# A change to a kernel

A Trainium2 kernel in raw Bass. Each change is traced through the code before it is run; then its result is given, and at the end why.

## The inputs

The reference program's inputs, by name, type and shape:

~~~text
L0_attn_hidden_states: float32 [4, 512, 256]
L0_attn_Wq: float32 [256, 2048]
L0_attn_Wk: float32 [256, 512]
L0_attn_Wv: float32 [256, 512]
L0_attn_Wo: float32 [2048, 256]
L0_ffn_gate_w: float32 [8, 256]
L0_ffn_w_gate: float32 [8, 256, 176]
L0_ffn_w_up: float32 [8, 256, 176]
L0_ffn_w_down: float32 [8, 176, 256]
~~~

## The kernel

This version passes the check below. Parts that the changes do not touch are left out, as marked.

~~~python
from contextlib import ExitStack
import concourse.bass as bass
from concourse import mybir
F32 = mybir.dt.float32
F32R = mybir.dt.float32r
BF16 = mybir.dt.bfloat16
ALU = mybir.AluOpType
ACT = mybir.ActivationFunctionType
AX_X = mybir.AxisListType.X
P128 = 128
B, N, HID = 4, 512, 256
H, KV, D = 16, 4, 128
GQ = H // KV
C = N // P128
NG = B * KV
NU = NG * C
KT2 = HID // P128
QKV = GQ * D + 2 * D
QK = GQ * D + D
GATE_NORM = 16.0
GCLAMP = 80.0 * GATE_NORM
EPS = 1e-5
E, F = 8, 176
FT = E * F // P128
TILES = B * N // P128
NGRP = B * N // 512
NEG = -1.0e30
WJOB = KT2 * 2 * P128 + HID
assert WJOB == QKV
def later(eng, sem, value):
    if isinstance(value, int) and value <= 0:
        return
    eng.wait_ge(sem, value)
def tri(c):
    return c * (c + 1) // 2
def layer_kernel(nc, x_rows, x_cols, wqkv, wo_in, wffn, gate, rope_cos, rope_sin, cmat, cmask, csel, out):
    with ExitStack() as ctx:
        def sb(name, shape, dt):
            return ctx.enter_context(nc.sbuf_tensor(name, shape, dt))
        def pb(name, shape):
            return ctx.enter_context(nc.psum_tensor(name, shape, F32))
        def sem(name):
            return ctx.enter_context(nc.semaphore(name))
# ... lines 44 to 53 left out
        cm = sb("cm", [P128, 3 * P128 + 2], F32)
        ident = cm[:, 0:128]
        keep = cm[:, 128:256]
        gmat = cm[:, 256:384]
        halves = cm[:, 384:386]
# ... lines 59 to 74 left out
        KT_lo = sb("KT_lo", [P128, C * P128], F32R)
        qdT = sb("qdT", [P128, 2, GQ * P128], F32)
        kdT = sb("kdT", [P128, P128], F32)
        pr = sb("pr", [P128, GQ, N], F32)
        wT = sb("wT", [P128, C, GQ * P128], F32)
        am = sb("am", [P128, GQ * P128], F32)
        oT_hi = sb("oT_hi", [P128, GQ * P128], F32R)
        oT_lo = sb("oT_lo", [P128, GQ * P128], F32R)
        V = sb("V", [P128, C, D], F32)
        U = sb("U", [P128, D], F32)
# ... lines 85 to 109 left out
        rk2 = sb("rk2", [P128, 4 * E * E], F32)
        prf = pr[:, :, :].rearrange("p a b -> p (a b)")
        wTf = wT[:, :, :].rearrange("p a b -> p (a b)")
        qkvf = qkv[:, :, :].rearrange("p a b -> p (a b)")
        eqkf = eqk[:, :, :].rearrange("p a b -> p (a b)")
# ... lines 115 to 126 left out
        sg = wTf[:, 0:1024].rearrange("p (a n) -> p a n", a=2)
        lgT = qdT[:, 0, :]
        cmb = rqT[:, :].rearrange("p (a n) -> p a n", a=4)
        x2 = rpf[:, 0:1024].rearrange("p (a n) -> p a n", a=4)
        xo = prf[:, 0:1024].rearrange("p (a n) -> p a n", a=4)
        xs_hi = ring_hi[:, 0:1024].rearrange("p (c k n) -> p c k n", c=C, k=KT2)
        xs_lo = ring_lo[:, 0:1024].rearrange("p (c k n) -> p c k n", c=C, k=KT2)
        S = pb("S", [P128, 4, 512])
        PR = pb("PR", [P128, 1024])
        OA = pb("OA", [P128, 512])
        MS = pb("MS", [P128, 512])
        s_w0 = [sem("s_w0a"), sem("s_w0b")]
        s_wor = sem("s_wor")
        s_sphi, s_splo = sem("s_sphi"), sem("s_splo")
        s_job = [sem("s_job0"), sem("s_job1")]
        s_jhi, s_jlo = sem("s_jhi"), sem("s_jlo")
        s_cst, s_xin, s_zero, s_tab = (sem(n) for n in ("s_cst", "s_xin", "s_zero", "s_tab"))
        s_xr = [sem("s_xr0"), sem("s_xr1")]
        s_xhs, s_xls = sem("s_xhs"), sem("s_xls")
        s_proj, s_cp, s_mx, s_eq, s_na, s_ea, s_ln = (sem(n) for n in ("s_proj", "s_cp", "s_mx", "s_eq", "s_na", "s_ea", "s_ln"))
        s_re, s_gl, s_rt, s_rp = (sem(n) for n in ("s_re", "s_gl", "s_rt", "s_rp"))
        s_g, s_gc, s_eg, s_qd = (sem(n) for n in ("s_g", "s_gc", "s_eg", "s_qd"))
        s_trq, s_trd, s_trk, s_rqT, s_rql, s_qdT, s_kT = (sem(n) for n in ("s_trq", "s_trd", "s_trk", "s_rqT", "s_rql", "s_qdT", "s_kT"))
        s_sc, s_nm, s_exp, s_rl, s_pn = (sem(n) for n in ("s_sc", "s_nm", "s_exp", "s_rl", "s_pn"))
        s_at, s_am, s_pt, s_wta, s_wtd = (sem(n) for n in ("s_at", "s_am", "s_pt", "s_wta", "s_wtd"))
        s_v, s_o, s_kv, s_kvr, s_U, s_oT, s_oTl, s_op, s_acc = (sem(n) for n in ("s_v", "s_o", "s_kv", "s_kvr", "s_U", "s_oT", "s_oTl", "s_op", "s_acc"))
        s_bn, s_ve, s_rs = ([None] + [sem(f"{n}{i}") for i in (1, 2)] for n in ("s_bn", "s_ve", "s_rs"))
        s_x1, s_x1a = sem("s_x1"), sem("s_x1a")
        s_t1, s_xhi, s_xlo, s_lgt, s_lgs, s_lg = (sem(n) for n in ("s_t1", "s_xhi", "s_xlo", "s_lgt", "s_lgs", "s_lg"))
        s_ro, s_lx, s_pe, s_cb, s_ctt, s_ct = (sem(n) for n in ("s_ro", "s_lx", "s_pe", "s_cb", "s_ctt", "s_ct"))
        s_gu, s_bc, s_sg, s_m, s_h, s_hhi, s_hlo, s_dn = (sem(n) for n in ("s_gu", "s_bc", "s_sg", "s_m", "s_h", "s_hhi", "s_hlo", "s_dn"))
        s_x2, s_xo, s_out, s_dnt = (sem(n) for n in ("s_x2", "s_xo", "s_out", "s_dnt"))
        wv_hi = w_hi[:, :].rearrange("p (v n) -> p v n", v=KV)
        wv_lo = w_lo[:, :].rearrange("p (v n) -> p v n", v=KV)
        jobs = []
        for v in range(1, KV):
            for a in (0, WJOB):
                jobs.append((wqkv[:, v, a:a + WJOB], [(wv_hi[:, v, a:a + WJOB], wv_lo[:, v, a:a + WJOB])]))
        for a in range(H * HID // 2, H * HID, WJOB):
            b = min(a + WJOB, H * HID)
            jobs.append((wo_in[:, a:b], [(wo_hi[:, a:b], wo_lo[:, a:b])]))
        n_attn = len(jobs)
        JOBS_AT = (0, 3, 5, 7, 9)
        assert JOBS_AT[C] == n_attn
        sel_at = [(w_lo[:, FT * KT2 * 2 * P128:], 0), (oT_hi[:, :], 4), (oT_lo[:, :], 8)]
        def ffn_piece(f):
            return (wffn[:, f], [(gu_hi[:, f].rearrange("p k w c -> p (k w c)"), gu_lo[:, f].rearrange("p k w c -> p (k w c)")),
                                 (dn_hi[:, f, :], dn_lo[:, f, :])])
        def sel_piece(i):
            a, b = sel_at[i][1], min(sel_at[i][1] + 4, FT)
            return (csel[:, a * P128:b * P128], [(sel_at[i][0][:, 0:(b - a) * P128], None)])
        def sel_of(f):
            return sel_at[f // 4][0][:, (f % 4) * P128:(f % 4 + 1) * P128]
# ... lines 180 to 186 left out
        def job_stage(j):
            src = jobs[j][0]
            if len(src.shape) == 3:
                return stage[:, j % 2, 0:src.shape[1] * src.shape[2]].rearrange("p (a b) -> p a b", a=src.shape[1])
            return stage[:, j % 2, 0:src.shape[1]]
        def wq_cols(t, kv, k, a, b):
            v = t[:, :].rearrange("p (v k n) -> p v k n", v=KV, k=KT2)
            if isinstance(kv, int):
                return v[:, kv, k, a:b]
            return v[:, bass.ds(kv, 1), k, a:b].rearrange("p o n -> p (o n)")
        def kv_of(g, c):
            g2 = g + c // C
            return g2 % KV
        def tile_of(g, c):
            return ((g + c // C) // KV) * C + c % C
        def acc_tile(g, c):
            t = tile_of(g, c)
            if isinstance(t, int):
                return acc[:, t, :]
            return acc[:, bass.ds(t, 1), :].rearrange("p o n -> p (o n)")
# ... lines 207 to 209 left out
            def load_x(g, c):
                u = C * g + c
                later(sp, s_xls, u - 1)
                t = tile_of(g, c)
                cols = slice(t * P128, (t + 1) * P128) if isinstance(t, int) else bass.ds(t * P128, P128)
                sp.dma_start(xraw[:, c % 2, :, :], x_cols.rearrange("(k p) t -> p k t", p=P128)[:, :, cols]).then_inc(s_xr[c % 2], 16)
            def load_job(j):
                later(sp, s_jlo, j - 1)
                sp.dma_start(job_stage(j), jobs[j][0]).then_inc(s_job[j % 2], 16)
# ... lines 219 to 251 left out
        def _(pe):
            def project(g, c, between=None, at=3):
                u = C * g + c
                cc = c % C
                kv = kv_of(g, c)
                pe.wait_ge(s_xls, u + 1)
                later(pe, s_cp, u)
                later(pe, s_rqT, u - 1)
                if c > 2:
                    pe.wait_ge(s_rql, 3 * g + c - 2)
                later(pe, s_qdT, u - 1)
                steps = [(k, x, w) for k in range(KT2) for x, w in ((xs_hi, w_hi), (xs_hi, w_lo), (xs_lo, w_hi))]
                for i, (k, x, w) in enumerate(steps):
                    if between and i == at:
                        between()
                    for a, b in ((0, 512), (512, QKV)):
                        last = pe.matmul(PR[:, a:b], x[:, cc, k, :], wq_cols(w, kv, k, a, b),
                                         start=(i == 0), stop=(i == len(steps) - 1))
                last.then_inc(s_proj, 1)
            def gate_sums(g, c):
                u = C * g + c
                cc = c % C
                pe.wait_ge(s_gl, u + 1)
                later(pe, s_kT, 3 * u)
                if c - 2 < C - 1:
                    later(pe, s_kvr, 3 * g + c - 1)
                pe.matmul(MS[:, 0:128], gmat, gl[:, :], start=True, stop=True)
                pe.matmul(MS[:, 128:130], gl[:, :], halves, start=True, stop=True).then_inc(s_g, 1)
            def turn(g, c, has_next):
                u = C * g + c
# ... lines 282 to 285 left out
                for h in range(GQ):
                    last = pe.transpose(PR[:, h * 128:(h + 1) * 128], rp[:, par, h * 128:(h + 1) * 128], ident)
                last.then_inc(s_trq, 1)
                pe.wait_ge(s_qd, 5 * (u + 1))
                for h in range(GQ):
                    last = pe.transpose(PR[:, 512 + h * 128:512 + (h + 1) * 128], qd[:, par, h * 128:(h + 1) * 128], ident)
                last.then_inc(s_trd, 1)
                pe.wait_ge(s_gc, u + 1)
                later(pe, s_acc, u - 1)
                pe.transpose(MS[:, 0:128], rp[:, par, 512:640], ident)
                pe.transpose(MS[:, 128:256], qd[:, par, 512:640], ident).then_inc(s_trk, 1)
            def score(g, c):
                u = C * g + c
                n = P128 * (c + 1)
                later(pe, s_wta, 6 * g + tri(c - 1) if c else 6 * g)
                later(pe, s_wtd, u)
                for h in range(GQ):
                    pe.matmul(S[:, h, n - 128:n], maskb[:, 0, :], maskb[:, 1, :], start=True, stop=False, skip_group_check=True)
                pe.wait_ge(s_rqT, u + 1)
                pe.wait_ge(s_kT, 3 * u + 3)
                if c:
                    pe.wait_ge(s_rql, 3 * g + c)
                whole, split = ((rqT, k0T),), ((rq_hi, KT_hi), (rq_hi, KT_lo), (rq_lo, KT_hi))
                for h in range(GQ):
                    steps = split if c else whole
                    for i, (q, k) in enumerate(steps):
                        last = pe.matmul(S[:, h, 0:n], q[:, h * 128:(h + 1) * 128], k[:, 0:n], start=False,
                                         stop=(i == len(steps) - 1), skip_group_check=True)
                    if h % 2:
                        last.then_inc(s_sc, 1)
            def gla_matrix(g, c):
                u = C * g + c
                later(pe, s_oTl, u)
                pe.wait_ge(s_qdT, u + 1)
                pe.matmul(OA[:, :], kdT[:, :], qdT[:, c % 2, :], start=True, stop=True).then_inc(s_at, 1)
            def output(g, c):
                u = C * g + c
                kv = kv_of(g, c)
                pe.wait_ge(s_oTl, u + 1)
                steps = [(h, o, w) for h in range(GQ) for o, w in ((oT_hi, wo_hi), (oT_hi, wo_lo), (oT_lo, wo_hi))]
                for i, (h, o, w) in enumerate(steps):
                    a = (kv * GQ + h) * HID
                    r = w[:, a:a + HID] if isinstance(a, int) else w[:, bass.ds(a, HID)]
                    last = pe.matmul(MS[:, 0:HID], o[:, h * 128:(h + 1) * 128], r, start=(i == 0), stop=(i == len(steps) - 1))
                last.then_inc(s_op, 1)
            def turn_weights(g, c):
                u = C * g + c
                pe.wait_ge(s_pn, 4 * (u + 1))
                for j in range(c + 1):
                    for h in range(GQ):
                        last = pe.transpose(S[:, j, h * 128:(h + 1) * 128], pr[:, h, j * 128:(j + 1) * 128], ident)
                    last.then_inc(s_pt, 1)
            def gather(g, c, has_next, between=None):
                u = C * g + c
                pe.wait_ge(s_am, u + 1)
                if c:
                    pe.wait_ge(s_U, 3 * g + c)
                    pe.matmul(OA[:, :], U[:, :], qdT[:, c % 2, :], start=True, stop=False)
                pe.wait_ge(s_v, u + 1)
                for j in range(c + 1):
                    if between and j == 1:
                        between()
                    if j < c:
                        pe.wait_ge(s_wta, 6 * g + tri(c - 1) + j + 1)
                    else:
                        pe.wait_ge(s_wtd, u + 1)
                    last = pe.matmul(OA[:, :], V[:, j, :], wT[:, j, :], start=(c == 0 and j == 0), stop=(j == c))
                last.then_inc(s_o, 1)
                if c < C - 1:
                    pe.wait_ge(s_kT, 3 * (u + 2))
                    pe.matmul(MS[:, 384:512], qd[:, c % 2, 512:640], V[:, c, :], start=True, stop=True).then_inc(s_kv, 1)
            def step(g, c, first=False, last=False):
                n1, n2 = not (last and c >= 3), not (last and c >= 2)
                score(g, c)
                if c:
                    gla_matrix(g, c)
                if n1 and c != 1:
                    gate_sums(g, c + 1)
                if not n1:
                    turn_x1(0, 0)
                    turn_x1(0, 1)
                if n2:
                    if c == 2 and not last:
                        pe.wait_ge(s_jlo, 2 if first else n_attn)
                    if c == 0:
                        project(g, c + 2, lambda: gla_matrix(g, c), at=2)
                    elif c == 1:
                        project(g, c + 2, lambda: gate_sums(g, c + 1), at=4)
                    else:
                        project(g, c + 2)
                if n1:
                    pe.wait_ge(s_gc, C * g + c + 2)
                else:
                    pe.wait_ge(s_kvr, 3 * NG)
                if not (first and c == 0):
                    output(g - 1 if c == 0 else g, C - 1 if c == 0 else c - 1)
                turn_weights(g, c)
                if n1:
                    turn(g, c + 1, n2)
                else:
                    route(0)
                gather(g, c, n1, None if n1 else lambda: turn_logits(0))
            def side(n, k):
                return PR[:, k * 512:(k + 1) * 512] if n == 0 else OA[:, :]
            def turn_x1(n, k):
                pe.wait_ge(s_x1, 4 * (n + 1))
                if n and k == 0:
                    pe.wait_ge(s_ct, n)
                if n and k == 1:
                    pe.wait_ge(s_xlo, 2 * n + 1)
                for i in range(4):
                    last = pe.transpose(side(n, k)[:, i * 128:(i + 1) * 128], x1s[:, i, k * 128:(k + 1) * 128], ident)
                last.then_inc(s_t1, 1)
            def route(n):
                pe.wait_ge(s_xlo, 2 * n + 2)
                if n == 0:
                    pe.wait_ge(s_jlo, gate_job + 1)
                steps = [(k, w, x) for k in range(KT2) for w, x in ((gate_hi, x1T_hi), (gate_lo, x1T_hi), (gate_hi, x1T_lo))]
                for i, (k, w, x) in enumerate(steps):
                    last = pe.matmul(side(n, 0), w[:, k, :], x[:, n % 2, k, :], start=(i == 0), stop=(i == len(steps) - 1))
                last.then_inc(s_lgt, 1)
            def turn_logits(n):
                pe.wait_ge(s_lgs, n + 1)
                for i in range(4):
                    last = pe.transpose(side(n, 1)[:, i * 128:(i + 1) * 128], lgT[:, i * 128:(i + 1) * 128], ident)
                last.then_inc(s_lg, 1)
            def turn_comb(n):
                pe.wait_ge(s_cb, n + 1)
                for i in range(4):
                    last = pe.transpose(side(n, 0)[:, i * 128:(i + 1) * 128], cmb[:, i, :], ident)
                last.then_inc(s_ctt, 1)
            def gate_up(n, f):
                q0 = FT * n + f
                pe.wait_ge(s_jlo, ffn_job[f] + 1)
                pe.wait_ge(s_xlo, 2 * n + 2)
                later(pe, s_m, q0 - 1)
                steps = [(k, w, x) for k in range(KT2) for w, x in ((gu_hi, x1T_hi), (gu_lo, x1T_hi), (gu_hi, x1T_lo))]
                for q in range(2):
                    for i, (k, w, x) in enumerate(steps):
                        last = pe.matmul(S[:, 2 * q + q0 % 2, :], w[:, f, k, q, :], x[:, n % 2, k, :],
                                         start=(i == 0), stop=(i == len(steps) - 1))
                    last.then_inc(s_gu, 1)
            def spread_comb(n, f):
                pe.wait_ge(s_ct, n + 1)
                later(pe, s_h, FT * n + f)
                pe.wait_ge(s_jlo, sel_job[f // 4] + 1)
                pe.matmul(MS[:, :], sel_of(f), combT, start=True, stop=True).then_inc(s_bc, 1)
            def down(n, f):
                q0 = FT * n + f
# ... lines 435 to 438 left out
                for i in range(4):
                    t = slice(i * 128, (i + 1) * 128)
                    for j, (hh, w) in enumerate(((hT_hi, dn_hi), (hT_hi, dn_lo), (hT_lo, dn_hi))):
                        last = pe.matmul(PR[:, i * 256:(i + 1) * 256], hh[:, q0 % 2, t], w[:, f, :],
                                         start=(f == 0 and j == 0 and i % 2 == 0), stop=(f == FT - 1 and j == 2),
                                         skip_group_check=True)
                    if q0 == FT * NGRP - 1:
                        last.then_inc(s_dnt, 1)
                if q0 < FT * NGRP - 1:
                    last.then_inc(s_dn, 1)
            pe.wait_ge(s_splo, 1)
            project(0, 0, lambda: pe.wait_ge(s_splo, 2))
            pe.wait_ge(s_cst, 64)
            project(0, 1)
            gate_sums(0, 0)
            turn(0, 0, True)
            for c in range(C):
                if c == 1:
                    pe.wait_ge(s_splo, 3)
                step(0, c, first=True)
            pe.wait_ge(s_splo, 4)
            with pe.Fori(1, NG - 1) as g:
                for c in range(C):
                    step(g, c)
            for c in range(C):
                step(NG - 1, c, last=True)
            gate_up(0, 0)
            turn_comb(0)
            pe.wait_ge(s_acc, NU - 1)
            output(NG - 1, C - 1)
            gate_up(0, 1)
            pe.wait_ge(s_acc, NU)
            for n in range(NGRP):
                for f in range(FT):
# ... lines 473 to 497 left out
        def _(act):
            def o_out(g, c):
                u = C * g + c
                act.wait_ge(s_o, u + 1)
                later(act, s_op, u)
                nc.scalar.copy(oT_hi[:, :], OA[:, :]).then_inc(s_oT, 1)
            def exps(g, c):
                u = C * g + c
                n = P128 * (c + 1)
                later(act, s_pt, 10 * g + tri(c))
                for h in range(GQ):
                    if h % 2 == 0:
                        act.wait_ge(s_nm, 2 * u + 1 + h // 2)
                    nc.scalar.activation(pr[:, h, 0:n], S[:, h, 0:n], ACT.Exp, bias=nm[:, h:h + 1], scale=1.0,
                                         accum_out=ls[:, h:h + 1]).then_inc(s_exp, 1)
            def exp_gates(g, c):
                u = C * g + c
                w = P128 + 2
                act.wait_ge(s_gc, u + 1)
                par = c % 2
                nc.scalar.activation(eg[:, par, 0:w], gc[:, 0:w], ACT.Exp, scale=1.0 / GATE_NORM).then_inc(s_eg, 1)
                nc.scalar.activation(eg[:, par, 130:258], gc[:, 0:128], ACT.Exp, scale=-1.0 / GATE_NORM).then_inc(s_eg, 1)
            def copy_out(g, c):
                u = C * g + c
                act.wait_ge(s_proj, u + 1)
                later(act, s_v, u - 3)
                nc.scalar.copy(qkv[:, c % C, :], PR[:, 0:QKV]).then_inc(s_cp, 1)
            def features(g, c):
                u = C * g + c
                par = c % 2
                act.wait_ge(s_mx, u + 1)
                later(act, s_qd, 5 * (u - 1))
                later(act, s_re, u)
                for h in range(GQ + 1):
                    last = nc.scalar.activation(eqk[:, par, h * 128:(h + 1) * 128], qkv[:, c % C, h * 128:(h + 1) * 128],
                                                ACT.Exp, bias=nmx[:, h:h + 1], scale=1.0, accum_out=se[:, h:h + 1])
                last.then_inc(s_eq, 1)
            def gate_logs(g, c):
                u = C * g + c
                act.wait_ge(s_na, u + 1)
                nc.scalar.activation(eabs[:, :], nabs[:, :], ACT.Exp).then_inc(s_ea, 1)
                act.wait_ge(s_ea, u + 1)
                later(act, s_gl, u)
                nc.scalar.activation(lnp[:, :], eabs[:, :], ACT.Ln, bias=1.0).then_inc(s_ln, 1)
            def weights_out(g, c):
                u = C * g + c
                later(act, s_o, u)
                for j in range(c):
                    act.wait_ge(s_pt, 10 * g + tri(c) + j + 1)
                    nc.scalar.copy(wT[:, j, :], S[:, j, :]).then_inc(s_wta, 1)
            def q_out(g, c):
                u = C * g + c
                act.wait_ge(s_trq, u + 1)
                later(act, s_sc, 2 * u)
                nc.scalar.copy(rq_hi[:, :] if c % C else rqT[:, :], PR[:, 0:512]).then_inc(s_rqT, 1)
            def qd_out(g, c):
                u = C * g + c
                act.wait_ge(s_trd, u + 1)
                later(act, s_o, u - 1)
                nc.scalar.copy(qdT[:, c % 2, :], PR[:, 512:1024]).then_inc(s_qdT, 1)
            def step(g, c, first=False, last=False):
                n1, n2 = not (last and c >= 3), not (last and c >= 2)
                if c != 1 and not (first and c == 0):
                    o_out(g - 1 if c == 0 else g, C - 1 if c == 0 else c - 1)
                exps(g, c)
                if n1:
                    exp_gates(g, c + 1)
                if n2:
                    copy_out(g, c + 2)
                if not n1:
                    x1_hi(0, 0)
                    x1_hi(0, 1)
                if first and c:
                    act.wait_ge(s_splo, 3 if c == 1 else 4)
                weights_out(g, c)
                if n1:
                    q_out(g, c + 1)
                    qd_out(g, c + 1)
                if c == 0:
                    o_out(g, c)
                if n2:
                    features(g, c + 2)
                    gate_logs(g, c + 2)
            def side(n, k):
                return PR[:, k * 512:(k + 1) * 512] if n == 0 else OA[:, :]
            def x1_hi(n, k):
                act.wait_ge(s_t1, 2 * n + k + 1)
                nc.scalar.copy(x1T_hi[:, n % 2, k, :], side(n, k)).then_inc(s_xhi, 1)
            def logits_out(n):
                act.wait_ge(s_lgt, n + 1)
                nc.scalar.copy(lgT, side(n, 0)).then_inc(s_lgs, 1)
            def router_exp(n):
                act.wait_ge(s_lx, n + 1)
                nc.scalar.activation(pe_[:, :, :], lx[:, :, :], ACT.Exp).then_inc(s_pe, 1)
            def comb_out(n):
                act.wait_ge(s_ctt, n + 1)
                later(act, s_bc, FT * n)
                nc.scalar.copy(combT, side(n, 0)).then_inc(s_ct, 1)
            def silu(n, f):
                q0 = FT * n + f
                act.wait_ge(s_gu, 2 * q0 + 2)
                later(act, s_m, q0 - 1)
                nc.scalar.activation(sg[:, q0 % 2, :], S[:, q0 % 2, :], ACT.Silu).then_inc(s_sg, 1)
            def h_hi(n, f):
                q0 = FT * n + f
                act.wait_ge(s_h, q0 + 1)
                later(act, s_dn, q0 - 1)
                nc.scalar.copy(hT_hi[:, q0 % 2, :], hbuf[:, q0 % 2, :]).then_inc(s_hhi, 1)
            def wo_high(i):
                a = slice(i * 1024, (i + 1) * 1024)
                nc.scalar.copy(wo_hi[:, a], wTf[:, a]).then_inc(s_sphi, 1)
# ... lines 609 to 623 left out
            for c in range(C):
                step(0, c, first=True)
                if c == 0:
                    wo_high(1)
# ... lines 628 to 630 left out
            for c in range(C):
                step(NG - 1, c, last=True)
            logits_out(0)
            router_exp(0)
# ... lines 635 to 653 left out
        @block.vector
        def _(dve):
            def exp_view(t):
                return t.rearrange("p (h d) -> p h d", d=128)
            def move_v(g, c):
                u = C * g + c
                later(dve, s_o, u)
                nc.vector.tensor_copy(V[:, c, :], qkv[:, c, 640:768]).then_inc(s_v, 1)
            def o_low(g, c):
                dve.wait_ge(s_oT, C * g + c + 1)
                nc.vector.tensor_tensor(oT_lo[:, :], OA[:, :], oT_hi[:, :].bitcast(F32), ALU.subtract).then_inc(s_oTl, 1)
            def score_max(g, c, pair):
                u = C * g + c
                n = P128 * (c + 1)
                dve.wait_ge(s_sc, 2 * u + 1 + pair)
                later(dve, s_exp, 4 * u)
                nc.vector.tensor_reduce(nm[:, 2 * pair:2 * pair + 2], S[:, 2 * pair:2 * pair + 2, 0:n], AX_X, ALU.max,
                                        negate=True).then_inc(s_nm, 1)
            def mask_gla(g, c):
                u = C * g + c
                dve.wait_ge(s_at, u + 1)
                nc.vector.tensor_tensor(exp_view(am[:, :]), exp_view(OA[:, :]),
                                        keep.rearrange("p (o t) -> p o t", o=1).to_broadcast([P128, GQ, P128]),
                                        ALU.mult).then_inc(s_am, 1)
            def update_state(g, c):
                u = C * g + c
                dve.wait_ge(s_kv, 3 * g + c)
                dve.wait_ge(s_eg, 2 * (u + 1))
                if c == 1:
                    nc.vector.tensor_copy(Ut[:, :], MS[:, 384:512]).then_inc(s_kvr, 1)
                else:
                    nc.vector.tensor_tensor(Ut[:, :], MS[:, 384:512], U[:, :], ALU.add).then_inc(s_kvr, 1)
                dve.wait_ge(s_kvr, 3 * g + c)
                later(dve, s_o, u)
                nc.vector.tensor_scalar(U[:, :], Ut[:, :], eg[:, 1 - c % 2, 129:130], eg[:, c % 2, 128:129],
                                        ALU.mult, ALU.mult).then_inc(s_U, 1)
            def normalise(g, c, pair):
                u = C * g + c
                n = P128 * (c + 1)
                dve.wait_ge(s_exp, 4 * u + 2 * pair + 2)
                nc.vector.reciprocal(rl[:, 2 * pair:2 * pair + 2], ls[:, 2 * pair:2 * pair + 2]).then_inc(s_rl, 1)
                dve.wait_ge(s_rl, 2 * u + pair + 1)
                for h in (2 * pair, 2 * pair + 1):
                    nc.vector.tensor_scalar(pr[:, h, 0:n], pr[:, h, 0:n], rl[:, h:h + 1], None, ALU.mult).then_inc(s_pn, 1)
            def clamp_gates(g, c):
                u = C * g + c
                w = P128 + 2
                dve.wait_ge(s_g, u + 1)
                later(dve, s_eg, 2 * u)
                nc.vector.tensor_scalar(gc[:, 0:w], MS[:, 0:w], -GCLAMP, GCLAMP, ALU.max, ALU.min).then_inc(s_gc, 1)
            def decay(g, c):
                u = C * g + c
                par = c % 2
                dve.wait_ge(s_eg, 2 * (u + 1))
                dve.wait_ge(s_re, u + 1)
                later(dve, s_trk, u - 1)
                if (c - 2) % C < C - 1:
                    later(dve, s_kv, kv_count(g, c - 2))
                for h in range(GQ + 1):
                    e = eg[:, par, 0:128] if h < GQ else eg[:, par, 130:258]
                    nc.vector.scalar_tensor_tensor(out=qd[:, par, h * 128:(h + 1) * 128], in0=eqk[:, par, h * 128:(h + 1) * 128],
                                                   scalar=rse[:, par, h:h + 1], in1=e, op0=ALU.mult,
                                                   op1=ALU.mult).then_inc(s_qd, 1)
            def kv_count(g, c):
                return 3 * g + c + 1 if c >= 0 else 3 * g + min(c + 1, 0)
            def add_output(g, c):
                u = C * g + c
                dve.wait_ge(s_op, u + 1)
                a = acc_tile(g, c)
                nc.vector.scalar_tensor_tensor(out=a, in0=MS[:, 0:HID], scalar=0.5, in1=a, op0=ALU.mult,
                                               op1=ALU.add).then_inc(s_acc, 1)
            def prepare(g, c):
                u = C * g + c
                x = qkv[:, c % C, 0:QK]
                dve.wait_ge(s_cp, u + 1)
                later(dve, s_eq, u)
                nc.vector.tensor_reduce(nmx[:, :], exp_view(x), AX_X, ALU.max, negate=True).then_inc(s_mx, 1)
                later(dve, s_ea, u)
                k = qkv[:, c % C, 512:640]
                nc.vector.scalar_tensor_tensor(out=nabs[:, :], in0=k, scalar=-1.0, in1=k, op0=ALU.mult,
                                               op1=ALU.min).then_inc(s_na, 1)
            def add_gla(g, c):
                u = C * g + c
                dve.wait_ge(s_pt, 10 * g + tri(c) + c + 1)
                dve.wait_ge(s_am, u + 1)
                later(dve, s_o, u)
                nc.vector.tensor_tensor(wT[:, c, :], S[:, c, :], am[:, :], ALU.add).then_inc(s_wtd, 1)
            def wo_low(i):
                dve.wait_ge(s_sphi, i + 3)
                a = slice(i * 1024, (i + 1) * 1024)
                nc.vector.tensor_tensor(wo_lo[:, a], wTf[:, a], wo_hi[:, a].bitcast(F32), ALU.subtract).then_inc(s_splo, 1)
            def k_out(g, c):
                u = C * g + c
                dve.wait_ge(s_trk, u + 1)
                later(dve, s_sc, 2 * u)
                later(dve, s_at, u)
                a = slice((c % C) * 128, (c % C + 1) * 128)
                if c % C == 0:
                    nc.vector.tensor_copy(k0T[:, :], MS[:, 0:128])
                nc.vector.tensor_copy(KT_hi[:, a], MS[:, 0:128]).then_inc(s_kT, 1)
                nc.vector.tensor_copy(kdT[:, :], MS[:, 128:256]).then_inc(s_kT, 1)
                dve.wait_ge(s_kT, 3 * u + 1)
                nc.vector.tensor_tensor(KT_lo[:, a], MS[:, 0:128], KT_hi[:, a].bitcast(F32), ALU.subtract).then_inc(s_kT, 1)
            def q_low(g, c):
                u = C * g + c
                if c % C:
                    dve.wait_ge(s_rqT, u + 1)
                    nc.vector.tensor_tensor(rq_lo[:, :], PR[:, 0:512], rq_hi[:, :].bitcast(F32), ALU.subtract).then_inc(s_rql, 1)
            def log_gates(g, c):
                u = C * g + c
                par = c % 2
                dve.wait_ge(s_eq, u + 1)
                later(dve, s_qd, 5 * (u - 1))
                nc.vector.reciprocal(rse[:, par, :], se[:, :]).then_inc(s_re, 1)
                dve.wait_ge(s_ln, u + 1)
                later(dve, s_g, u)
                nc.vector.scalar_tensor_tensor(out=gl[:, :], in0=qkv[:, c % C, 512:640], scalar=0.0, in1=lnp[:, :],
                                               op0=ALU.min, op1=ALU.subtract).then_inc(s_gl, 1)
            def step(g, c, first=False, last=False):
                n1, n2 = not (last and c >= 3), not (last and c >= 2)
                if c > 1:
                    o_low(g, c - 1)
                if c:
                    update_state(g, c)
                score_max(g, c, 0)
                if c == 0 and not first:
                    o_low(g - 1, C - 1)
                score_max(g, c, 1)
                if c == 1:
                    log_gates(g, c + 1)
                if c:
                    mask_gla(g, c)
                if n1 and c == 1:
                    clamp_gates(g, c + 1)
                normalise(g, c, 0)
                move_v(g, c)
                if n1 and c != 1:
                    clamp_gates(g, c + 1)
                normalise(g, c, 1)
                if c == 0:
                    mask_gla(g, c)
                if n1:
                    decay(g, c + 1)
                else:
                    x1_lo(0, 0)
                    x1_lo(0, 1)
                if first and c == 0:
                    wo_low(0)
                else:
                    add_output(g - 1 if c == 0 else g, C - 1 if c == 0 else c - 1)
                if n2 and c:
                    prepare(g, c + 2)
                if last and c == 1:
                    norm_stats(1, 0)
                    norm_aggr(1, 0)
                if last and c == 2:
                    norm1(0)
                if first and c in (0, 2):
                    dve.wait_ge(s_splo, 4 if c else 3)
                add_gla(g, c)
                if n1:
                    k_out(g, c + 1)
                    q_low(g, c + 1)
                if c == 0:
                    prepare(g, c + 2)
                    o_low(g, c)
                if n2 and c:
                    log_gates(g, c + 2)
                if first and c == 1:
                    wo_low(1)
            def side(n, k):
                return PR[:, k * 512:(k + 1) * 512] if n == 0 else OA[:, :]
            def norm_stats(which, n):
                for i in range(4):
                    nc.vector.bn_stats(st[which][:, i, :], acc[:, 4 * n + i, :] if which == 1 else x2[:, i, :]).then_inc(s_bn[which], 1)
            def norm_aggr(which, n):
                dve.wait_ge(s_bn[which], 8 * n + 4)
                if which == 1:
                    later(dve, s_x1a, 4 * n)
                for i in range(4):
                    nc.vector.bn_aggr(mv[which][:, i, :], st[which][:, i, :]).then_inc(s_bn[which], 1)
                dve.wait_ge(s_bn[which], 8 * n + 8)
                nc.vector.tensor_scalar(ve[which][:, :], mv[which][:, :, 1], EPS, None, ALU.add).then_inc(s_ve[which], 1)
            def norm1(n):
                dve.wait_ge(s_rs[1], n + 1)
                later(dve, s_t1, 2 * n)
                for i in range(4):
                    nc.vector.tensor_scalar(x1s[:, i, :], acc[:, 4 * n + i, :], mv[1][:, i, 0:1], rstd[1][:, i:i + 1],
                                            ALU.subtract, ALU.mult).then_inc(s_x1, 1)
            def x1_lo(n, k):
                dve.wait_ge(s_xhi, 2 * n + k + 1)
                nc.vector.tensor_tensor(x1T_lo[:, n % 2, k, :], side(n, k), x1T_hi[:, n % 2, k, :].bitcast(F32),
                                        ALU.subtract).then_inc(s_xlo, 1)
            routed = [0]
            def link(ins):
                routed[0] += 1
                ins.then_inc(s_ro, 1)
                dve.wait_ge(s_ro, routed[0])
            def route_rank(n):
# ... lines 853 to 855 left out
                nc.vector.tensor_tensor(lx[:, :, :], lg[:, :, :], small[:, 0:4].rearrange("p (a o) -> p a o", o=1)
                                        .to_broadcast([P128, 4, E]), ALU.subtract).then_inc(s_lx, 1)
                me = lg[:, :, :].rearrange("p a (e o) -> p a e o", o=1).to_broadcast([P128, 4, E, E])
                you = lg[:, :, :].rearrange("p a (o e) -> p a o e", o=1).to_broadcast([P128, 4, E, E])
                r1 = rk1[:, :].rearrange("p (a e f) -> p a e f", a=4, e=E)
                r2 = rk2[:, :].rearrange("p (a e f) -> p a e f", a=4, e=E)
                link(nc.vector.tensor_tensor(r1, you, me, ALU.is_gt))
                link(nc.vector.tensor_tensor(r2, you, me, ALU.is_equal))
                link(nc.vector.tensor_tensor(r2, r2, tri8[:, :, :].rearrange("p (o e) f -> p o e f", o=1)
                                             .to_broadcast([P128, 4, E, E]), ALU.mult))
                link(nc.vector.tensor_tensor(rk1[:, :], rk1[:, :], rk2[:, :], ALU.add))
                link(nc.vector.tensor_reduce(rank[:, :, :], r1, AX_X, ALU.add))
                link(nc.vector.tensor_scalar(topm[:, :, :], rank[:, :, :], 2.0, None, ALU.is_lt))
            def route_weigh(n):
                dve.wait_ge(s_pe, n + 1)
                link(nc.vector.tensor_reduce(small[:, 4:8], pe_[:, :, :], AX_X, ALU.add))
                link(nc.vector.reciprocal(small[:, 8:12], small[:, 4:8]))
                link(nc.vector.tensor_tensor(comb[:, :, :], pe_[:, :, :], topm[:, :, :], ALU.mult))
                link(nc.vector.tensor_tensor(comb[:, :, :], comb[:, :, :], small[:, 8:12]
                                             .rearrange("p (a o) -> p a o", o=1).to_broadcast([P128, 4, E]), ALU.mult))
                link(nc.vector.tensor_copy(cmb[:, :, 0:E].bitcast(F32R), comb[:, :, :]))
                nc.vector.tensor_tensor(cmb[:, :, E:2 * E], comb[:, :, :], cmb[:, :, 0:E], ALU.subtract).then_inc(s_cb, 1)
            def multiply(n, f):
                q0 = FT * n + f
                dve.wait_ge(s_sg, q0 + 1)
                nc.vector.tensor_tensor(am[:, :], sg[:, q0 % 2, :], S[:, 2 + q0 % 2, :], ALU.mult).then_inc(s_m, 1)
                if n and f == 1:
                    add_ffn(n - 1)
                dve.wait_ge(s_m, q0 + 1)
                dve.wait_ge(s_bc, q0 + 1)
                later(dve, s_hhi, q0 - 1)
                nc.vector.tensor_tensor(hbuf[:, q0 % 2, :], am[:, :], MS[:, :], ALU.mult).then_inc(s_h, 1)
            def h_lo(n, f):
                q0 = FT * n + f
                dve.wait_ge(s_hhi, q0 + 1)
                later(dve, s_dn, q0 - 1)
                nc.vector.tensor_tensor(hT_lo[:, q0 % 2, :], hbuf[:, q0 % 2, :], hT_hi[:, q0 % 2, :].bitcast(F32),
                                        ALU.subtract).then_inc(s_hlo, 1)
            def add_ffn(n):
                dve.wait_ge(s_dn, FT * (n + 1))
                dve.wait_ge(s_x1a, 4 * n + 4)
                nc.vector.tensor_tensor(x2.rearrange("p a n -> p (a n)"), PR[:, :],
                                        acc[:, 4 * n:4 * n + 4, :].rearrange("p a n -> p (a n)"), ALU.add).then_inc(s_x2, 1)
            def norm2(n):
                dve.wait_ge(s_rs[2], n + 1)
                later(dve, s_out, 16 * n)
                for i in range(4):
                    nc.vector.tensor_scalar(xo[:, i, :], x2[:, i, :], mv[2][:, i, 0:1], rstd[2][:, i:i + 1],
                                            ALU.subtract, ALU.mult).then_inc(s_xo, 1)
            def finish_half(k):
                dve.wait_ge(s_rs[2], NGRP + k)
                for i in (2 * k, 2 * k + 1):
                    nc.vector.tensor_scalar(xo[:, i, :], x2[:, i, :], mv[2][:, i, 0:1], rstd[2][:, i:i + 1],
                                            ALU.subtract, ALU.mult).then_inc(s_xo, 1)
            nc.vector.memset(gate_hi[:, :, :].bitcast(F32), 0.0).then_inc(s_zero, 1)
            nc.vector.memset(gate_lo[:, :, :].bitcast(F32), 0.0).then_inc(s_zero, 1)
# ... lines 912 to 924 left out
            for c in range(C):
                step(0, c, first=True)
            with dve.Fori(1, NG - 1) as g:
                for c in range(C):
                    step(g, c)
            for c in range(C):
                step(NG - 1, c, last=True)
            nc.vector.memset(rqT[:, :], 0.0).then_inc(s_zero, 1)
            dve.wait_ge(s_zero, 3)
# ... lines 934 to 968 left out
            for k in range(2):
                dve.wait_ge(s_dnt, 2 * k + 2)
                nc.vector.tensor_tensor(x2[:, 2 * k:2 * k + 2, :].rearrange("p a n -> p (a n)"), PR[:, 512 * k:512 * k + 512],
                                        acc[:, 4 * n + 2 * k:4 * n + 2 * k + 2, :].rearrange("p a n -> p (a n)"),
                                        ALU.add).then_inc(s_x2, 1)
                dve.wait_ge(s_x2, n + k + 1)
                for i in (2 * k, 2 * k + 1):
# ... lines 976 to 982 left out
                nc.vector.tensor_scalar(ve[2][:, 2 * k:2 * k + 2], mv[2][:, 2 * k:2 * k + 2, 1], EPS, None,
                                        ALU.add).then_inc(s_ve[2], 1)
            finish_half(1)
        @block.gpsimd
        def _(pool):
            def rotate(g, c):
                u = C * g + c
                x4 = qkv[:, c % C, 0:QK].rearrange("p (h w d) -> p h w d", w=2, d=64)
                pool.wait_ge(s_cp, u + 1)
                later(pool, s_rp, u)
                later(pool, s_trk, u - 1)
                for t, src, to in ((cos, x4, rp[:, c % 2, :]), (sin, x4[:, :, ::-1, :], rt[:, :])):
                    tab = t[:, c % C, :].rearrange("p (o w d) -> p o w d", o=1, w=2).to_broadcast([P128, GQ + 1, 2, 64])
                    nc.gpsimd.tensor_tensor(to.rearrange("p (h w d) -> p h w d", w=2, d=64), src, tab,
                                            ALU.mult).then_inc(s_rt, 1)
                pool.wait_ge(s_rt, 2 * (u + 1))
                nc.gpsimd.tensor_tensor(rp[:, c % 2, :], rp[:, c % 2, :], rt[:, :], ALU.add).then_inc(s_rp, 1)
            def x_wait(g, c):
                u = C * g + c
                pool.wait_ge(s_xr[c % 2], 16 * (2 * g + c // 2 + 1))
                later(pool, s_proj, u - 3)
            def x_split(g, c):
                u = C * g + c
                hi, lo, raw = xs_hi[:, c % C, :, :], xs_lo[:, c % C, :, :], xraw[:, c % 2, :, :]
                nc.gpsimd.tensor_scalar(hi, raw, 1.0, 0.0, ALU.mult, ALU.add).then_inc(s_xhs, 1)
                pool.wait_ge(s_xhs, u + 1)
                nc.gpsimd.tensor_tensor(lo, raw, hi.bitcast(F32), ALU.subtract).then_inc(s_xls, 1)
            def split(j):
                pool.wait_ge(s_job[j % 2], 16 * (j // 2 + 1))
                at = 0
                for i, (hi, lo) in enumerate(jobs[j][1]):
# ... lines 1014 to 1017 left out
                    at += n
                    nc.gpsimd.tensor_scalar(hi, raw, 1.0, 0.0, ALU.mult, ALU.add).then_inc(s_jhi, 1)
                    jh[0] += 1
                    if lo is None:
# ... lines 1022 to 1027 left out
            jh = [0]
            def step(g, c, last=False):
                if not last:
                    x_wait(g, c + 4)
                if not (last and c >= 2):
                    rotate(g, c + 2)
                if not last:
                    x_split(g, c + 4)
            def keep_norm1(n):
                pool.wait_ge(s_x1, 4 * n + 4)
                for i in range(4):
                    a = acc[:, 4 * n + i, :]
                    nc.gpsimd.tensor_scalar(a, a, mv[1][:, i, 0:1], rstd[1][:, i:i + 1],
                                            ALU.subtract, ALU.mult).then_inc(s_x1a, 1)
            def rs(which, n):
                pool.wait_ge(s_ve[which], n + 1)
                nc.gpsimd.tensor_tensor(rstd[which][:, :], ve[which][:, :], neghalf[:, :], ALU.pow).then_inc(s_rs[which], 1)
# ... lines 1045 to 1066 left out
            for c in range(C):
# ... lines 1068 to 1074 left out
                for kind, i in late_jobs[3 * c:3 * c + 3] if c < C - 1 else late_jobs[3 * c:]:
                    if kind == "s":
                        pool.wait_ge(s_proj, NU)
                        if i:
                            pool.wait_ge(s_op, NU)
                        split(sel_job[i])
                    else:
                        pool.wait_ge(s_proj, NU - C if i < 9 else NU)
                        pool.wait_ge(s_op, NU - 2 * C if i < 8 else NU - C)
                        split(ffn_job[i])
            for n in range(NGRP):
# ... lines 1086 to 1094 left out
def kernel(L0_attn_hidden_states, L0_attn_Wq, L0_attn_Wk, L0_attn_Wv, L0_attn_Wo, L0_ffn_gate_w, L0_ffn_w_gate,
# ... lines 1096 to 1100 left out
    def by_kv(w, heads):
        return w.reshape(KT2, P128, KV, heads * D).transpose(1, 2, 0, 3)
# ... lines 1103 to 1105 left out
    def features(w):
        return np.asarray(w).transpose(1, 0, 2).reshape(KT2, P128, FT, P128).transpose(1, 2, 0, 3)
# ... lines 1108 to 1134 left out
    for name, a in named.items():
        a = np.ascontiguousarray(a)
        arrays["in_" + name] = a
        aps[name] = nc.dram_tensor("in_" + name, a.shape, mybir.dt.from_np(a.dtype), kind="ExternalInput").ap()
    out = nc.dram_tensor("out_0", (B, N, HID), F32, kind="ExternalOutput").ap()
# ... lines 1140 to 1143 left out
~~~

## The check

Each version is built for the chip and then run in the instruction-level simulator with its race detector on. The run must end, and the outputs must be finite and agree with the reference within bounds. A version can fail by a data race, a semaphore race, a deadlock, NaN or inf, wrong values, a read of memory that it has not written, or a refusal by the build. The simulator fills memory that was never written with NaN and refuses most reads of bytes that still belong to an earlier tile. The race detector takes semaphore waits and drains, with what follows from them, as order. Queue order serves between TensorE's matmuls and transposes, except in the row-tile case below; on another engine it does not order a compute instruction's write after an earlier compute instruction's read, whatever the distance. It also counts as data races, when nothing orders them, two engines on one PSUM bank and 32-partition quadrant, reads included; two matmuls from different row tiles of one tiling mode into one bank and quadrant; and two Pool instructions in which different Q7 cores both read or both write the same 16 partitions, the cores being counted from each operand's start partition. A wait on an engine's compute instruction covers its earlier compute instructions. Most reads of SBUF or PSUM bytes last written under another tensor's name are refused, padding included.

## Change 1, to the kernel above

~~~diff
--- before.py
+++ after.py
@@ -148,7 +148,7 @@
         s_g, s_gc, s_eg, s_qd = (sem(n) for n in ("s_g", "s_gc", "s_eg", "s_qd"))
         s_trq, s_trd, s_trk, s_rqT, s_rql, s_qdT, s_kT = (sem(n) for n in ("s_trq", "s_trd", "s_trk", "s_rqT", "s_rql", "s_qdT", "s_kT"))
         s_sc, s_nm, s_exp, s_rl, s_pn = (sem(n) for n in ("s_sc", "s_nm", "s_exp", "s_rl", "s_pn"))
-        s_at, s_am, s_pt, s_wta, s_wtd = (sem(n) for n in ("s_at", "s_am", "s_pt", "s_wta", "s_wtd"))
+        s_pt, s_wta, s_wtd = (sem(n) for n in ("s_pt", "s_wta", "s_wtd"))
         s_v, s_o, s_kv, s_kvr, s_U, s_oT, s_oTl, s_op, s_acc = (sem(n) for n in ("s_v", "s_o", "s_kv", "s_kvr", "s_U", "s_oT", "s_oTl", "s_op", "s_acc"))
         s_bn, s_ve, s_rs = ([None] + [sem(f"{n}{i}") for i in (1, 2)] for n in ("s_bn", "s_ve", "s_rs"))
         s_x1, s_x1a = sem("s_x1"), sem("s_x1a")
@@ -313,11 +313,6 @@
                                          stop=(i == len(steps) - 1), skip_group_check=True)
                     if h % 2:
                         last.then_inc(s_sc, 1)
-            def gla_matrix(g, c):
-                u = C * g + c
-                later(pe, s_oTl, u)
-                pe.wait_ge(s_qdT, u + 1)
-                pe.matmul(OA[:, :], kdT[:, :], qdT[:, c % 2, :], start=True, stop=True).then_inc(s_at, 1)
             def output(g, c):
                 u = C * g + c
                 kv = kv_of(g, c)
@@ -331,13 +326,19 @@
             def turn_weights(g, c):
                 u = C * g + c
                 pe.wait_ge(s_pn, 4 * (u + 1))
-                for j in range(c + 1):
+                pe.wait_ge(s_qdT, u + 1)
+                for h in range(GQ):
+                    pe.matmul(S[:, c, h * 128:(h + 1) * 128], pr[:, h, c * 128:(c + 1) * 128], ident, start=(h == 0),
+                              stop=False, is_transpose=True, skip_group_check=True)
+                pe.matmul(S[:, c, :], kdT[:, :], qdT[:, c % 2, :], start=False, stop=True,
+                          skip_group_check=True).then_inc(s_pt, 1)
+                for j in range(c):
                     for h in range(GQ):
                         last = pe.transpose(S[:, j, h * 128:(h + 1) * 128], pr[:, h, j * 128:(j + 1) * 128], ident)
                     last.then_inc(s_pt, 1)
             def gather(g, c, has_next, between=None):
                 u = C * g + c
-                pe.wait_ge(s_am, u + 1)
+                later(pe, s_oTl, u)
                 if c:
                     pe.wait_ge(s_U, 3 * g + c)
                     pe.matmul(OA[:, :], U[:, :], qdT[:, c % 2, :], start=True, stop=False)
@@ -357,8 +358,6 @@
             def step(g, c, first=False, last=False):
                 n1, n2 = not (last and c >= 3), not (last and c >= 2)
                 score(g, c)
-                if c:
-                    gla_matrix(g, c)
                 if n1 and c != 1:
                     gate_sums(g, c + 1)
                 if not n1:
@@ -367,9 +366,7 @@
                 if n2:
                     if c == 2 and not last:
                         pe.wait_ge(s_jlo, 2 if first else n_attn)
-                    if c == 0:
-                        project(g, c + 2, lambda: gla_matrix(g, c), at=2)
-                    elif c == 1:
+                    if c == 1:
                         project(g, c + 2, lambda: gate_sums(g, c + 1), at=4)
                     else:
                         project(g, c + 2)
@@ -543,7 +540,7 @@
                 u = C * g + c
                 later(act, s_o, u)
                 for j in range(c):
-                    act.wait_ge(s_pt, 10 * g + tri(c) + j + 1)
+                    act.wait_ge(s_pt, 10 * g + tri(c) + j + 2)
                     nc.scalar.copy(wT[:, j, :], S[:, j, :]).then_inc(s_wta, 1)
             def q_out(g, c):
                 u = C * g + c
@@ -669,12 +666,6 @@
                 later(dve, s_exp, 4 * u)
                 nc.vector.tensor_reduce(nm[:, 2 * pair:2 * pair + 2], S[:, 2 * pair:2 * pair + 2, 0:n], AX_X, ALU.max,
                                         negate=True).then_inc(s_nm, 1)
-            def mask_gla(g, c):
-                u = C * g + c
-                dve.wait_ge(s_at, u + 1)
-                nc.vector.tensor_tensor(exp_view(am[:, :]), exp_view(OA[:, :]),
-                                        keep.rearrange("p (o t) -> p o t", o=1).to_broadcast([P128, GQ, P128]),
-                                        ALU.mult).then_inc(s_am, 1)
             def update_state(g, c):
                 u = C * g + c
                 dve.wait_ge(s_kv, 3 * g + c)
@@ -732,12 +723,13 @@
                 k = qkv[:, c % C, 512:640]
                 nc.vector.scalar_tensor_tensor(out=nabs[:, :], in0=k, scalar=-1.0, in1=k, op0=ALU.mult,
                                                op1=ALU.min).then_inc(s_na, 1)
-            def add_gla(g, c):
-                u = C * g + c
-                dve.wait_ge(s_pt, 10 * g + tri(c) + c + 1)
-                dve.wait_ge(s_am, u + 1)
+            def keep_diagonal(g, c):
+                u = C * g + c
+                dve.wait_ge(s_pt, 10 * g + tri(c) + 1)
                 later(dve, s_o, u)
-                nc.vector.tensor_tensor(wT[:, c, :], S[:, c, :], am[:, :], ALU.add).then_inc(s_wtd, 1)
+                nc.vector.tensor_tensor(exp_view(wT[:, c, :]), exp_view(S[:, c, :]),
+                                        keep.rearrange("p (o t) -> p o t", o=1).to_broadcast([P128, GQ, P128]),
+                                        ALU.mult).then_inc(s_wtd, 1)
             def wo_low(i):
                 dve.wait_ge(s_sphi, i + 3)
                 a = slice(i * 1024, (i + 1) * 1024)
@@ -746,7 +738,8 @@
                 u = C * g + c
                 dve.wait_ge(s_trk, u + 1)
                 later(dve, s_sc, 2 * u)
-                later(dve, s_at, u)
+                if c:
+                    dve.wait_ge(s_pt, 10 * g + tri(c - 1) + 1)
                 a = slice((c % C) * 128, (c % C + 1) * 128)
                 if c % C == 0:
                     nc.vector.tensor_copy(k0T[:, :], MS[:, 0:128])
@@ -781,8 +774,6 @@
                 score_max(g, c, 1)
                 if c == 1:
                     log_gates(g, c + 1)
-                if c:
-                    mask_gla(g, c)
                 if n1 and c == 1:
                     clamp_gates(g, c + 1)
                 normalise(g, c, 0)
@@ -790,8 +781,6 @@
                 if n1 and c != 1:
                     clamp_gates(g, c + 1)
                 normalise(g, c, 1)
-                if c == 0:
-                    mask_gla(g, c)
                 if n1:
                     decay(g, c + 1)
                 else:
@@ -810,7 +799,7 @@
                     norm1(0)
                 if first and c in (0, 2):
                     dve.wait_ge(s_splo, 4 if c else 3)
-                add_gla(g, c)
+                keep_diagonal(g, c)
                 if n1:
                     k_out(g, c + 1)
                     q_low(g, c + 1)
~~~

### Trace

1. Hunks in order.
 - Semaphores `s_at` and `s_am` are dropped.
 - PE `gla_matrix` (wrote `OA` from `kdT`, `qdT`) is removed.
 - `turn_weights` now waits `s_qdT`, does the diagonal block first into `S[:, c, :]` with four `is_transpose` matmuls, adds `kdT`×`qdT` there, then increments `s_pt`. Blocks j<c follow.
 - `gather` swaps its `s_am` wait for `s_oTl`.
 - PE `step` loses two `gla_matrix` calls, one of them a `between`.
 - ACT `weights_out` waits `s_pt` one higher.
 - DVE `mask_gla` is removed. `add_gla` becomes `keep_diagonal`, which reads `S[:, c, :]` and `keep` and writes `wT[:, c, :]`.
 - `k_out` swaps `s_at` for `s_pt`.
 - DVE `step` follows.

2. Does the algebra hold? Before: `wT[c] = prT + keep*A`. After: `wT[c] = keep*(prT + A)`. `exps` runs after the mask matmul `maskb` has put its term on the diagonal block `S[:, h, n-128:n]`, which makes excluded keys zero in `pr`. `keep` selected the same key/query pairs for A, in the same [key, query] orientation as the transposed `pr`. The two agree if `keep` is 0/1 with the causal shape, which its use as a mask says; its constants are not printed. A was unmasked in `OA` before too, so an overflow under the mask is not new.

3. Does the accumulation bank work? For c=0 the bank is `S[:, 0, :]`. Transpose h=0 has `start=True`, so the bank's bits are cleared and columns 0:128 are written. Transposes h=1..3 have `start=False`, find clear bits in 128:512 and overwrite. Then `pe.matmul(S[:, c, :], kdT, qdT, start=False)` adds where bits are set. The question is whether a transpose sets them. The Trainium skill's PSUM page says the exception is 2-byte or 1-byte outputs, and that an fp32 transpose did set the bit. `pr`, `ident` and the PSUM tensor are all F32. With h=1 using `start=True` the bits of h=0 would be lost; the code uses `start=(h == 0)`. The sum stands in all 512 columns. For c=3 the bank is 3 and the pattern is identical.

4. Are operands legal? `pe.transpose(out, in, ident)` is a matmul with the data stationary and the identity moving, and the new call passes `pr[...]` then `ident` in those places. The output is 128 columns of one bank; the A matmul is 512 fp32, exactly one bank. `kdT` and `qdT` are F32, as in the removed call. `keep_diagonal` has one PSUM input and one SBUF input; its views are `[128, 4, 128]`, as in `mask_gla`.

5. Is `S` bank c free when overwritten? `pe.wait_ge(s_pn, 4 * (u + 1))` needs all four `normalise` scalings, which need `s_exp` 4u+2 and 4u+4, so all `exps` reads of `S` are done, and `exps` needed `s_nm`, so the `score_max` reads are done. The next write of these banks is `score`, which waits `s_wtd` u and `s_wta`; `keep_diagonal` increments `s_wtd` once per unit. While DVE reads bank c, PE transposes and ACT copies touch only banks j<c. No collision remains there.

6. `s_pt` counts. Unit (g,c) adds c+1, starting from 10g+tri(c). For g=0, c=2: base 3; diagonal gives 4, j=0 gives 5, j=1 gives 6. `keep_diagonal` waits 4; `weights_out` waits `tri(2)+j+2` = 5 and 6. For c=0 the only increment is the diagonal, waited as 1. At c=3, g=15: base 156, diagonal 157, last 160. `exps` of the next unit waits the full base, so all `pr` reads are complete before `pr` is rewritten. Every wait fits its increment.

7. `kdT` reuse. `k_out(g, c)` overwrites `kdT`, last read by unit u-1's diagonal matmul. It waits `10 * g + tri(c - 1) + 1`. It is called with c+1: c=1 waits 10g+1 (unit c=0's diagonal), c=3 waits 10g+4, c=4 waits 10g+7, which is unit c=3. The prologue c=0 call skips the wait and has no previous reader. On the read side `score` waits `s_kT` 3u+3 earlier on PE, which covers the `kdT` write.

8. `qdT`. `qd_out` for u writes slot c%2 after `s_o` u-1, meaning unit u-2's `gather` ended. The new matmul of u-2 precedes that `gather` on PE, and PE matmuls complete in order, so its read is covered. The read side waits `s_qdT` u+1.

9. `OA`. Its only attention writer is now `gather`, whose `later(pe, s_oTl, u)` waits for `o_low` of unit u-1, itself after `o_out` by `s_oT`. At c=0 the first write is the V matmul with `start=(c == 0 and j == 0)`; at c>0 the U matmul has `start=True`. ACT's read waits `s_o`, so a bank conflict does not arise. At the tail, `turn_x1(1, ...)` uses `OA`; the PE comes to it after `output(NG - 1, C - 1)`, which waits `s_oTl` NU, so far as printed lines show.

10. Can the moved wait deadlock? `gather` at c=1 needs `o_low(g, 0)`, issued at the end of DVE step 0; that needs `o_out(g, 0)`, on ACT after `qd_out(g, 1)`, which needs only `s_trd` from PE's `turn`, before `gather(g, 0)`. At c=2, `o_low(g, 1)` opens the DVE step and ACT's `o_out(g, 1)` opens its own. At c=0, `o_low(g-1, 3)` is between the two `score_max` calls. All precede `normalise`, hence `s_pn`. No cycle.

11. Did removed waits carry hidden order? `s_at` gave DVE order behind `s_oTl` and `s_qdT`. The oT buffers are still guarded: `o_out` waits `s_op` u, and `output` waits `s_oTl`. `rl` is rewritten after `s_exp`, whose `exps` waited `s_pt`, which followed `s_pn`. `gc` has `s_eg`, `U` has `s_o`, and `wT[c]` has `later(dve, s_o, u)`. `s_am` placed PE behind `mask_gla`; `s_pn` still places it behind `normalise`. `MS` writes use `s_gc`, `s_acc`, `s_kvr` and `s_kT`, all unchanged. `PR` writes in `project` carry their own `s_qdT` u-1, so losing the `between` call removes nothing there.

12. `am` leftovers. `multiply` writes `am` before reading it under `s_m`, so no unwritten bytes are read. Lines of `turn` and others left out might name a dropped semaphore; they cannot be judged, and the diff leaves them untouched.

13. Weighing. No race, count error or stall survives. The riskiest new access is the `start=False` matmul onto transposed data in `S[:, c, :]`; `start=(h == 0)` with fp32 transposes closes it. The residual risk is how the builder and simulator treat a transpose inside an accumulation group. The forecast is a pass.

Verdict before the run: it passes the check (chance of passing: 82 in 100).

### Result

The version failed with a data race.

~~~text
PsumBankConflict: PSUM bank conflict (core 0): PE WRITE(PR) and the earlier Activation READ(PR) both use PSUM bank 5, partitions 0-31, and nothing orders them: the earlier instruction is Activation instruction #1179 and engine PE is only synchronized with Activation instructions through #1178.
Prior Instruction I-3617 : ACT TensorCopy wait:S[s_o]>=62 out=[dt.float32@qdT_set+512:[[1024, 128], [1, 512]]] in=[dt.float32@PR_set+512:[[1024, 128], [1, 512]]]  update:S[s_qdT]++1
Current Instruction I-1469 :  PE Matmult wait:S[s_x1]>=4 out=[dt.float32@PR_set+512:[[1024, 128], [1, 128]]] in=[dt.float32@cm_set:[[386, 128], [1, 128]], dt.float32@qkv_set+128:[[3072, 128], [1, 128]]] start_tensor_calc=True stop_tensor_calc=True is_transpose=True tile_size=(128, 128) tile_position=(0, 0) 
~~~

## Trying a fix

The Current Instruction is the first transpose of `turn_x1(0, 1)`, writing `PR` from column 512. The Prior Instruction is ACT `qd_out(15, 3)`: its wait for `s_o` 62 is `u - 1`, so `u` is 63, and it reads `PR[:, 512:1024]`. In PE's last `step`, `score` waits for `s_rqT` 64 and `s_rql`, which order the readers of columns 0:512 only. The removed `gla_matrix(g, c)` then waited for `s_qdT` 64 before `turn_x1`; that wait now stands in `turn_weights`, after it. No `project` runs there to supply one. At c=2, `turn_weights` still precedes `turn`, and `project` carries its own wait. The repair needs `s_qdT` at `NU` before the second half is written; placing it in `turn_x1` leaves the other steps unchanged.

~~~diff
--- before.py
+++ after.py
@@ -387,4 +387,6 @@
             def turn_x1(n, k):
                 pe.wait_ge(s_x1, 4 * (n + 1))
+                if n == 0 and k == 1:
+                    pe.wait_ge(s_qdT, NU)
                 if n and k == 0:
                     pe.wait_ge(s_ct, n)
~~~

`qd_out` increments `s_qdT` once in each of 64 units, so `NU` is reached exactly by the read in the message. That copy needs `s_trd` from the preceding PE step and `s_o` 62, neither of which depends on `turn_x1`, so no cycle forms. The attention loop has already run under the detector. What remains is a tail conflict hidden by this one, perhaps at left-out lines; the printed `S`, `OA` and `qdT` reuses have their waits. Chance of passing: 87 in 100.

The patched version passed the check.

The run confirms that the wait for `s_qdT` at `NU` closes the conflict, and no second fault showed in the tail; the patched version was not run on a chip. The patch cures the fault. It orders the second half of `PR` only, so `turn_x1(0, 0)` still need not wait for `qd_out`, and nothing of the change is given up. The printed lines show no other place to mend.

## Why change 1 failed

Before the change, the `gla_matrix` call between `score` and `turn_x1` protected bank 5: its `s_qdT` wait served its own operand, and also held back every later PE write to `PR`. The deciding rule is in the check and in the Trainium skill's PSUM page: TensorE writing while ScalarE reads one bank and quadrant raises an error, and the read mostly gets wrong data. A chip is exposed too, although whether the two overlap in time there was not run.

The trace in hindsight. Step 11 went wrong. It closed `PR` with "`PR` writes in `project` carry their own `s_qdT` u-1", as if `project` were the only later `PR` writer that relied on `s_qdT`. The printed `side` gives `PR` for n=0, and `step` calls `turn_x1` directly after the deleted `gla_matrix`. Walking the last PE step, where `project` is skipped, would have shown this.

Step 9 looked at `turn_x1(1, ...)` on `OA` but not at the n=0 calls. Step 10 said `qd_out(g, 1)` needs only `s_trd`; it also has a wait on `s_o`, which changes nothing about the cycle. Step 5 said that the next write of the `S` banks is `score`; after the last unit it is `gate_up(0, 0)` or `gate_up(0, 1)`, by bank, which the `s_wta` and `s_wtd` waits of the preceding `gather` keep in order. Step 13's "No race, count error or stall survives" is false. The accumulation in step 3, named the riskiest access, is also in the patched version, which passed.

To carry over. When a block holding a semaphore wait is removed or its wait moves later, list every instruction on that engine between the old place and the next wait that gives the same order, if there is one, the last iteration's special branches included, and check what still orders each one's reads and writes, by PSUM bank and quadrant as well as by bytes.
